# A change to a kernel

A Trainium2 kernel in raw Bass. Each change is traced through the code before it is run; then its result is given, and at the end why.

## The inputs

The reference program's inputs, by name, type and shape:

~~~text
x: float32 [32, 64, 128]
ctx_1024: float32 [32, 64, 128]
mask_Bx1x1xS2_bk0: bool [32, 1, 1, 64]
L0_xattn_Wq: float32 [128, 128]
L0_xattn_Wk: float32 [128, 128]
L0_xattn_Wv: float32 [128, 128]
L0_xattn_Wo: float32 [128, 128]
L0_ffn_router_w: float32 [16, 128]
L0_ffn_router_bias: float32 [16]
L0_ffn_up_proj: float32 [16, 128, 64]
L0_ffn_gate_proj: float32 [16, 128, 64]
L0_ffn_down_proj: float32 [16, 64, 128]
L0_ffn_sh_gate: float32 [128, 128]
L0_ffn_sh_up: float32 [128, 128]
L0_ffn_sh_down: float32 [128, 128]
~~~

## The kernel

This version passes the check below. Parts that the changes do not touch are left out, as marked.

~~~python
from contextlib import ExitStack
import numpy as np
import concourse.bass as bass
from concourse import mybir
F32 = mybir.dt.float32
F32R = mybir.dt.float32r
BF16 = mybir.dt.bfloat16
U8 = mybir.dt.uint8
U32 = mybir.dt.uint32
ALU = mybir.AluOpType
ACT = mybir.ActivationFunctionType
AX_X = mybir.AxisListType.X
P = 128
BATCHES, S, D = 32, 64, 128
HEADS, DK = 16, 8
TOKENS = BATCHES * S
TILES = TOKENS // P
BPT = P // S
HG = HEADS // 2
ROWS = HG * DK
PAIRS = HEADS // 2
DV = DK + 1
PW = 32
EXPERTS, E_DIM = 16, 64
EPAIRS = EXPERTS // 2
UNITS = EPAIRS + 1
GT = 4
GROUPS = TILES // GT
GN = GT * P
PARTS = 3
LN_EPS = 1e-5
W_MOE = 3 * UNITS * P
W_UNIT = 3 * P
W_STEP = W_MOE // TILES
SCORE_SCALE = float(DK) ** 0.5
def build_program(nc, x, ctx_nat, ctx_t, mask_row, mask_col, w_att, router_bias, w_moe, consts, ident_bf,
                  expert_sel, out):
    stack = ExitStack()
    with stack:
        def sb(name, shape, dt=F32):
            return stack.enter_context(nc.sbuf_tensor(name, shape, dt))
        def sem(name):
            return stack.enter_context(nc.semaphore(name))
        consts_sb = sb("consts_sb", [P, P + HG + 2 + EXPERTS])
        ident_sb = consts_sb[:, 0:P]
        hmask_sb = consts_sb[:, P:P + HG]
        half_mask_sb = consts_sb[:, P + HG:P + HG + 2]
        iota_sb = consts_sb[:, P + HG + 2:]
        identb_sb = sb("identb_sb", [P, P], BF16)
        bias_sb = sb("bias_sb", [P, EXPERTS])
        sel_sb = sb("sel_sb", [P, EPAIRS, P], BF16)
        w_att_sb = sb("w_att_sb", [P, 4 * D + EXPERTS])
        wq_sb, wk_sb, wv_sb, wo_sb = (w_att_sb[:, i * D:(i + 1) * D] for i in range(4))
        wr_sb = w_att_sb[:, 4 * D:]
# ... lines 55 to 61 left out
        mix_all = sb("mix_all", [P, TILES, P])
        xt2_hi = sb("xt2_hi", [P, TOKENS], F32R)
        xt2_lo = sb("xt2_lo", [P, TOKENS], F32R)
        comb_t = sb("comb_t", [P, TOKENS], BF16)
        mrow8 = sb("mrow8", [P, TOKENS], U8)
        mcol8 = sb("mcol8", [P, TILES + BATCHES], U8)
        valid_col = sb("valid_col", [P, TILES])
# ... lines 69 to 111 left out
        half_tanh = sb("half_tanh", [P, TILES])
        w_top = sb("w_top", [P, TILES, 2])
        comb = sb("comb", [P, TILES, EXPERTS])
        comb_b = sb("comb_b", [P, TILES, EXPERTS])
        comb3 = sb("comb3", [P, TILES // 2, PARTS, EXPERTS], BF16)
        sig = [sb(f"sig{p}", [P, GN]) for p in range(2)]
        hid_u = [sb(f"hid_u{p}", [P, GN]) for p in range(2)]
        hid = [sb(f"hid{k}", [P, GN]) for k in range(2)] + [cmix_sb[1]]
        hid_hi = [sb(f"hid_hi{k}", [P, GN], F32R) for k in range(3)]
        hid_lo = [sb(f"hid_lo{k}", [P, GN], F32R) for k in range(3)]
        moe_t = cmix_sb[0]
        banks = [stack.enter_context(nc.psum_tensor(f"bank{i}", [P, GN], F32)) for i in range(8)]
        s_x = [sem(f"s_xload{g}") for g in range(GROUPS)]
        s_const = sem("s_const")
        s_mask_col = sem("s_mask_col")
        s_mask_row = sem("s_mask_row")
        s_wproj = sem("s_wproj")
        s_wmoe = sem("s_wmoe")
# ... lines 130 to 172 left out
        s_att = sem("s_att")
        s_at = sem("s_at")
        s_at_sb = sem("s_at_sb")
# ... lines 176 to 194 left out
        s_route = [sem(f"s_route{h}") for h in range(2)]
        s_tanh = sem("s_tanh")
        s_w_top = sem("s_w_top")
        s_comb3 = sem("s_comb3")
        s_comb_zero = sem("s_comb_zero")
        s_ct = sem("s_ct")
        s_ct_sb = sem("s_ct_sb")
        s_gate = sem("s_gate")
        s_up = sem("s_up")
        s_cb = sem("s_cb")
        s_sig = sem("s_sig")
        s_hid_u = sem("s_hid_u")
        s_hid = sem("s_hid")
# ... lines 208 to 223 left out
        at_ps, wo_ps, tail_ps = (bank[:, 0:P] for bank in banks[2:5])
        gate_ps = [banks[5], banks[7]]
        up_ps = [banks[6], banks[0]]
        cb_ps = banks[1:3]
        moe_ps = banks[3]
        yt_ps = banks[4]
        yt_half = [banks[4], banks[1]]
        def bank_bf16(bank):
            return bank[:, :].bitcast(BF16)
        LEAD, TRAIL = -1, 3
        STEPS = 4
        def peel(step, t):
            step(t, t % 2, lambda lag: 0 <= t - lag < TILES)
        def pipeline(eng, step):
            start = TRAIL + 1
            bodies = (TILES - 2 - start) // STEPS
            end = start + bodies * STEPS
            for t in range(LEAD + 1, start):
                peel(step, t)
            with eng.Fori(0, bodies) as i:
                for k in range(STEPS):
                    step(i * STEPS + (start + k), (start + k) % 2, lambda lag: True)
            for t in range(end, TILES):
                peel(step, t)
        def expert_slots(eng, slot, first):
            for m in range(first, UNITS):
                slot(0, m)
            with eng.Fori(0, GROUPS - 1) as i:
                for m in range(UNITS):
                    slot(i + 1, m)
            for m in range(2):
                slot(GROUPS, m)
        def exists(g, m, back=0):
            n = g * UNITS + m - back if isinstance(g, int) else 0
            return 0 <= n < GROUPS * UNITS
        def back_to_buffer(m):
            return {0: 1, 1: 3}.get(m, 2)
        def last_half(h):
            first = (GROUPS - 1) * GT + h * GT // 2
            return slice(first, first + GT // 2)
        def hid_pieces(g, m):
            last_unit = isinstance(g, int) and (g, m) == (GROUPS, 0)
            return [slice(h * GN // 2, (h + 1) * GN // 2) for h in range(2)] if last_unit else [slice(0, GN)]
        def wait_hid(eng, g, m):
            if m == 0:
                eng.wait_ge(s_hid_u, g * UNITS + 1)
            elif m > 0:
                eng.wait_ge(s_hid, g * EPAIRS + m)
            else:
                eng.wait_ge(s_hid, g * EPAIRS + (m + 1))
        def expert_weights(eng, ops, half, written):
            tiles = slice(half * TILES // 2, (half + 1) * TILES // 2)
            shape = [P, TILES // 2, EXPERTS]
            eng.wait_ge(s_w_top, half + 1)
            for k, dst in ((0, comb), (1, comb_b)):
                last = ops.tensor_tensor(dst[:, tiles, :], dst[:, tiles, :], w_top[:, tiles, k:k + 1].broadcast_to(shape),
                                         ALU.mult)
            last.then_inc(written, 1)
            eng.wait_ge(written, 1)
            ops.tensor_tensor(comb[:, tiles, :], comb[:, tiles, :], comb_b[:, tiles, :], ALU.add).then_inc(written, 1)
            eng.wait_ge(written, 2)
            if half == 1:
                eng.wait_ge(s_ct, 1)
            for part in range(PARTS - 1):
                ops.tensor_copy(comb3[:, :, part, :], comb[:, tiles, :]).then_inc(written, 1)
                eng.wait_ge(written, 3 + 2 * part)
                ops.tensor_tensor(comb[:, tiles, :], comb[:, tiles, :], comb3[:, :, part, :],
                                  ALU.subtract).then_inc(written, 1)
                eng.wait_ge(written, 4 + 2 * part)
            ops.tensor_copy(comb3[:, :, PARTS - 1, :], comb[:, tiles, :]).then_inc(s_comb3, 1)
        def w_slice(w, u, kind):
            c = (3 * u + kind) * P
            return w[:, c:c + P]
        block = stack.enter_context(nc.Block())
        @block.sync
        def _(sp):
            sp.dma_start(x_sb[:, 0:GT, :], x_view[:, 0:GT, :]).then_inc(s_x[0], 16)
            sp.dma_start(consts_sb[:, :], consts).then_inc(s_const, 16)
            for p in range(2):
                sp.dma_start(ctxt_sb[p][:, :], ctx_t[:, p * GN:(p + 1) * GN]).then_inc(s_ctxt[p], 16)
                sp.dma_start(ctx_sb[p][:, :, :], ctx_view[:, p * GT:(p + 1) * GT, :]).then_inc(s_ctx[p], 16)
                sp.dma_start(x_sb[:, (p + 1) * GT:(p + 2) * GT, :], x_view[:, (p + 1) * GT:(p + 2) * GT, :]).then_inc(s_x[p + 1], 16)
            sp.dma_start(x_sb[:, 3 * GT:, :], x_view[:, 3 * GT:, :]).then_inc(s_x[3], 16)
            for p in range(2):
                g = p + 2
                sp.wait_ge(s_ctxv, g - 1)
                sp.dma_start(ctx_sb[p][:, :, :], ctx_view[:, g * GT:(g + 1) * GT, :]).then_inc(s_ctx[p], 16)
                sp.wait_ge(s_v, g - 1)
                sp.dma_start(ctxt_sb[p][:, :], ctx_t[:, g * GN:(g + 1) * GN]).then_inc(s_ctxt[p], 16)
            sp.dma_start(w_moe_sb[:, :], w_moe).then_inc(s_wmoe, 16)
            sp.dma_start(sel_sb[:, :, :], expert_sel).then_inc(s_wmoe, 16)
            sp.dma_start(identb_sb[:, :], ident_bf).then_inc(s_wmoe, 16)
            for n in range(GROUPS - 1 + 2):
                sp.wait_ge(s_y, n + 1)
                tiles = slice(n * GT, (n + 1) * GT) if n < GROUPS - 1 else last_half(n - (GROUPS - 1))
                sp.dma_start(out_view[:, tiles, :], x_sb[:, tiles, :]).then_inc(s_out, 16)
            sp.wait_ge(s_out, 16 * (GROUPS + 1))
        @block.gpsimd
        def _(pool):
            nc.gpsimd.memset(half_sb[:, :], 0.5).then_inc(s_half, 1)
            nc.gpsimd.memset(neg_half[:, :], -0.5).then_inc(s_half, 1)
            nc.gpsimd.memset(eps_sb[:, :], LN_EPS).then_inc(s_half, 1)
            for p in range(2):
                nc.gpsimd.memset(v_blk[p][:, :, :, :].rearrange("p b j w -> p (b j w)"), 0.0).then_inc(s_vwide, 1)
# ... lines 328 to 330 left out
            def rstd1_of(g):
                p = g % 2
                pool.wait_ge(s_mv1, g + 1)
                nc.gpsimd.tensor_tensor(veps1[p][:, :], mv1[p][:, :, 1], eps_sb[:, :], ALU.add).then_inc(s_veps1, 1)
                pool.wait_ge(s_veps1, g + 1)
                nc.gpsimd.tensor_tensor(rstd1[p][:, :], veps1[p][:, :], neg_half[:, :], ALU.pow).then_inc(s_rstd1, 1)
# ... lines 337 to 359 left out
                        hmask_sb.rearrange("p (h o) -> p h o", o=1).broadcast_to([P, HG, S]), ALU.mult)
                last.then_inc(s_blk, 1)
            rstd1_of(0)
            nc.gpsimd.memset(comb_t[:, :].bitcast(F32), 0.0).then_inc(s_comb_zero, 1)
            pool.wait_ge(s_const, 16)
            pool.wait_ge(s_ihalf, 1)
            for g in range(GROUPS):
                mix_of(g)
                if g == GROUPS - 2:
                    pool.wait_ge(s_q_sb, 1)
                    pool.wait_ge(s_k_sb, 1)
                    q_block(0, 0, first=True)
# ... lines 372 to 378 left out
            LOW_WEIGHTS = ((0, 1, 2), (3, 4), (5, 6), (7, 8))
# ... lines 380 to 384 left out
            def step(t, p, on):
                if on(-2):
                    q_block(t + 2, p, first=False)
                if on(2):
                    pool.wait_ge(s_mv2, t - 1)
                    nc.gpsimd.tensor_tensor(veps2[p][:, :], mv2[p][:, 1:2], eps_sb[:, 0:1], ALU.add).then_inc(s_veps2, 1)
                    pool.wait_ge(s_veps2, t - 1)
                    nc.gpsimd.tensor_tensor(rstd2[p][:, :], veps2[p][:, :], neg_half[:, 0:1],
                                            ALU.pow).then_inc(s_rstd2, 1)
                    pool.wait_ge(s_rstd2, t - 1)
                    pool.wait_ge(s_nmean2, t - 1)
                    nc.gpsimd.tensor_tensor(bias2[p][:, :], neg_mean2[p][:, :], rstd2[p][:, :], ALU.mult).then_inc(s_bias2, 1)
                if on(-2):
                    k_blocks(t + 2, p)
                elif t - (TILES - 2) < len(LOW_WEIGHTS):
                    for u in LOW_WEIGHTS[t - (TILES - 2)]:
                        low_weights(u)
                if on(2):
                    cols = bass.ds((t - 2) * P, P)
                    pool.wait_ge(s_xt2_hi, t - 1)
                    nc.gpsimd.tensor_tensor(xt2_lo[:, cols], xt2[p][:, :], xt2_hi[:, cols].bitcast(F32),
                                            ALU.subtract).then_inc(s_xt2_lo, 1)
            pipeline(pool, step)
            for t in range(TILES, TILES + TRAIL):
                peel(step, t)
            expert_weights(pool, nc.gpsimd, 1, s_route[1])
        @block.scalar
        def _(act):
            act.dma_start(mcol8[:, :], mask_col).then_inc(s_mask_col, 16)
            act.dma_start(mrow8[:, :], mask_row.broadcast_to([P, TOKENS])).then_inc(s_mask_row, 16)
            act.dma_start(w_att_sb[:, :], w_att).then_inc(s_wproj, 16)
            act.dma_start(bias_sb[:, :], router_bias.broadcast_to([P, EXPERTS])).then_inc(s_wproj, 16)
            def mask_row_of(g):
                nc.scalar.copy(mix_all[:, g * GT:(g + 1) * GT, :].rearrange("p t k -> p (t k)"),
                               mrow8[:, g * GN:(g + 1) * GN]).then_inc(s_mrow, 1)
# ... lines 420 to 422 left out
            def mask_ctx(g):
                act.wait_ge(s_ctx[g % 2], 16 * (g // 2 + 1))
                if g >= 2:
                    act.wait_ge(s_cmix, g - 1)
                for i in range(GT):
                    last = nc.scalar.mul(ctxv_sb[g % 2][:, i, :], ctx_sb[g % 2][:, i, :],
                                         valid_col[:, g * GT + i:g * GT + i + 1])
                last.then_inc(s_ctxv, 1)
# ... lines 431 to 447 left out
            mask_ctx(0)
            def step(t, p, on):
                q = 1 - p
                if isinstance(t, int) and t == TILES - 2:
                    tanh_of(0)
                if on(-1):
                    if isinstance(t, int) and t < 0:
                        act.wait_ge(s_vwide, 2)
                        act.wait_ge(s_vden, 2)
                        act.wait_ge(s_v_sb, 1)
                    elif isinstance(t, int) and t == 0:
                        act.wait_ge(s_v_sb, GROUPS)
                    nc.scalar.copy(v_blk[q][:, :, :, 0:2 * DV].rearrange("p b j w -> p (b j) w"),
                                   v_all[:, bass.ds(t + 1, 1), :, :, :, :].rearrange("p o b j e d -> p (o b j) (e d)"))\
                        .then_inc(s_vblk, 1)
                if on(0):
                    cols = bass.ds(t * W_STEP, W_STEP)
                    nc.scalar.copy(w_hi[:, cols], w_moe_sb[:, cols]).then_inc(s_w_hi, 1)
                def transposed(h):
                    act.wait_ge(s_pt[h], t + 1)
                    nc.scalar.copy(prob_t[p][:, h * GT:(h + 1) * GT, :],
                                   pt_ps[h][:, :].rearrange("p (j q) -> p j q", q=P)).then_inc(s_pt_sb[h], 1)
                def exponentials(g):
                    act.wait_ge(s_sub[g], t + 2)
                    nc.scalar.activation(prob[q][:, g * GN:(g + 1) * GN], prob[q][:, g * GN:(g + 1) * GN], ACT.Exp,
                                         scale=SCORE_SCALE).then_inc(s_exp[g], 1)
                if on(0):
                    transposed(0)
                if on(2):
                    act.wait_ge(s_bias2, t - 1)
                    nc.scalar.activation(xn2[p][:, :], x_sb[:, bass.ds(t - 2, 1), :].rearrange("p o d -> p (o d)"),
                                         ACT.Identity, scale=rstd2[p][:, :], bias=bias2[p][:, :]).then_inc(s_xn2, 1)
                if on(1):
                    act.wait_ge(s_at, t)
                    nc.scalar.copy(att_t[q][:, :], at_ps[:, 0:P]).then_inc(s_at_sb, 1)
                if on(0):
                    transposed(1)
                if on(2):
                    act.wait_ge(s_xt2, t - 1)
                    cols = bass.ds((t - 2) * P, P)
                    nc.scalar.copy(xt2[p][:, :], tail_ps[:, 0:P])
                    nc.scalar.copy(xt2_hi[:, cols], tail_ps[:, 0:P]).then_inc(s_xt2_hi, 1)
                if on(-1):
                    exponentials(0)
                if on(0):
                    act.wait_ge(s_pvt, t + 1)
                    nc.scalar.copy(pvt_sb[:, :], pvt_ps).then_inc(s_pvt_sb, 1)
                if on(-1):
                    exponentials(1)
            def tanh_of(half):
                tiles = slice(half * TILES // 2, (half + 1) * TILES // 2)
                act.wait_ge(s_top_f, (half + 1) * TILES // 2)
                nc.scalar.activation(half_tanh[:, tiles], gap[:, tiles], ACT.Tanh, scale=0.5).then_inc(s_tanh, 1)
            for g in range(GROUPS):
                project(g, g % 2)
            def silu(g, m):
                n, r = g * UNITS + m, m % 2
                act.wait_ge(s_gate, n + 1)
                if exists(g, m, back=2):
                    act.wait_ge(s_hid_u, n - back_to_buffer(m) + 1)
                nc.scalar.activation(sig[r][:, :], gate_ps[r][:, :], ACT.Silu).then_inc(s_sig, 1)
            def high_part(g, m):
                n, k = g * UNITS + m, (m - 1) % 3
                wait_hid(act, g, m - 1)
                if exists(g, m, back=4):
                    act.wait_ge(s_down, n - 3)
                for cols in hid_pieces(g, m):
                    nc.scalar.copy(hid_hi[k][:, cols], hid[k][:, cols]).then_inc(s_hid_hi, 1)
            def weights_to_sbuf(g, bank, columns):
                act.wait_ge(s_ct, g // 2 + 1)
                act.wait_ge(s_comb_zero, 1)
                nc.scalar.copy(comb_t[0:PARTS * EXPERTS, g * GN:(g + 1) * GN], bank_bf16(bank)[0:PARTS * EXPERTS, columns])\
                    .then_inc(s_ct_sb, 1)
            def slot(g, m):
                if m == 2 and exists(g, m, back=UNITS):
                    act.wait_ge(s_down, g * UNITS)
                    nc.scalar.copy(moe_t[:, :], moe_ps[:, :]).then_inc(s_moe_sb, 1)
                if exists(g, m):
                    silu(g, m)
                if exists(g, m, back=1):
                    high_part(g, m)
                if isinstance(g, int) and (g, m) == (0, UNITS - 1):
                    weights_to_sbuf(2, yt_ps, slice(0, GN))
                    weights_to_sbuf(3, yt_ps, slice(GN, 2 * GN))
            act.wait_ge(s_wmoe, 48)
            pipeline(act, step)
            silu(0, 0)
            silu(0, 1)
            peel(step, TILES)
            weights_to_sbuf(0, cb_ps[0], slice(0, GN))
            high_part(0, 1)
            weights_to_sbuf(1, cb_ps[0], slice(GN, 2 * GN))
            slot(0, 2)
            peel(step, TILES + 1)
            slot(0, 3)
# ... lines 543 to 550 left out
        def _(dve):
# ... lines 552 to 589 left out
            for e in range(2):
                rows = slice(e * S, (e + 1) * S)
                nc.vector.tensor_copy(
                    v_all[rows, :, :, :, e, DK].rearrange("p t b j -> p (t b) j"),
                    share_key[rows, :].rearrange("p (c o) -> p c o", o=1).broadcast_to([S, BATCHES, PAIRS])).then_inc(s_vden, 1)
            def top_two(half):
                tiles = slice(half * TILES // 2, (half + 1) * TILES // 2)
                shape = [P, TILES // 2, EXPERTS]
                iota_bc = iota_sb.rearrange("p (o e) -> p o e", o=1).broadcast_to(shape)
                dve.wait_ge(s_top_f, (half + 1) * TILES // 2)
                for k, dst in ((0, comb), (1, comb_b)):
                    nc.vector.tensor_tensor(dst[:, tiles, :], iota_bc, top_f[:, tiles, k:k + 1].broadcast_to(shape),
                                            ALU.is_equal)
                dve.wait_ge(s_tanh, half + 1)
                for k, sign in ((0, -0.5), (1, 0.5)):
                    last = nc.vector.tensor_scalar(w_top[:, tiles, k], half_tanh[:, tiles], sign, 0.5, ALU.mult, ALU.add)
                last.then_inc(s_w_top, 1)
            def step(t, p, on):
                q = 1 - p
# ... lines 609 to 657 left out
                if on(-1):
                    for g in range(2):
# ... lines 660 to 662 left out
                        nc.vector.tensor_tensor(
                            prob[q][:, g * GN:(g + 1) * GN].rearrange("p (h s) -> p h s", s=S),
                            score_ps[g][:, :].rearrange("p (h s) -> p h s", s=S),
                            smax[q][:, g * HG:(g + 1) * HG].rearrange("p (h o) -> p h o", o=1).broadcast_to([P, HG, S]),
                            ALU.subtract).then_inc(s_sub[g], 1)
                if isinstance(t, int) and t == TILES - 1:
                    top_two(0)
                    expert_weights(dve, nc.vector, 0, s_route[0])
            for g in range(GROUPS):
                p = g % 2
                if g == GROUPS - 1:
# ... lines 674 to 695 left out
            def product(g, m):
                n, r = g * UNITS + m, m % 2
                dve.wait_ge(s_sig, n + 1)
                dve.wait_ge(s_up, n + 1)
                dst = hid_u[r] if m > 0 else hid[m % 3]
                nc.vector.tensor_tensor(dst[:, :], sig[r][:, :], up_ps[r][:, :], ALU.mult).then_inc(s_hid_u, 1)
            def low_part(g, m):
                n, k = g * UNITS + m, (m - 1) % 3
                if exists(g, m, back=4):
                    dve.wait_ge(s_down, n - 3)
                for h, cols in enumerate(hid_pieces(g, m)):
                    dve.wait_ge(s_hid_hi, n + h)
                    nc.vector.tensor_tensor(hid_lo[k][:, cols], hid[k][:, cols], hid_hi[k][:, cols].bitcast(F32),
                                            ALU.subtract).then_inc(s_hid_lo, 1)
            def weighted(g, m):
                n, r = g * UNITS + m, m % 2
                dve.wait_ge(s_hid_u, n + 1)
                dve.wait_ge(s_cb, g * EPAIRS + m)
                nc.vector.tensor_tensor(hid[m % 3][:, :], hid_u[r][:, :], cb_ps[r][:, :], ALU.mult).then_inc(s_hid, 1)
            def slot(g, m):
                if exists(g, m):
                    product(g, m)
                if exists(g, m, back=1):
                    low_part(g, m)
                if exists(g, m) and m > 0:
                    weighted(g, m)
                if m == 3 and exists(g, m, back=UNITS):
                    result(g - 1)
# ... lines 724 to 733 left out
            slot(0, 4)
            slot(0, 5)
            top_two(1)
            expert_slots(dve, slot, 6)
            for h in range(2):
                rows = x_sb[:, last_half(h), :]
                dve.wait_ge(s_yt, GROUPS + h)
                nc.vector.tensor_tensor(rows, yt_half[h][:, 0:GN // 2].rearrange("p (t d) -> p t d", d=D), rows,
                                        ALU.add).then_inc(s_y, 1)
        @block.tensor
        def _(pe):
            def keep_busy(products):
                for _ in range(products):
                    nc.tensor.matmul(score_ps[0][:, 0:P], half_sb[:, :], half_sb[:, :], start=True, stop=True)
# ... lines 748 to 791 left out
            def values_as_rows(t):
                pe.wait_ge(s_pvt_sb, t + 1)
                for g in range(2):
                    last = nc.tensor.transpose(pv_ps[:, g * P:(g + 1) * P], pvt_sb[:, g * P:(g + 1) * P], ident_sb)
                last.then_inc(s_pv, 1)
            def attention_transposed(t, p):
                pe.wait_ge(s_att, t + 1)
                nc.tensor.transpose(at_ps, att[p][:, :, :].rearrange("p h d -> p (h d)"), ident_sb).then_inc(s_at, 1)
            def output_projection(t, p):
                pe.wait_ge(s_at_sb, t + 1)
                nc.tensor.matmul(wo_ps, att_t[p][:, :], wo_sb, start=True, stop=True).then_inc(s_wo, 1)
            def norm_transposed(t, p):
                pe.wait_ge(s_xn2, t + 1)
                if not (isinstance(t, int) and t < 1):
                    pe.wait_ge(s_logit_sb, t)
                nc.tensor.transpose(tail_ps, xn2[p][:, :], ident_sb).then_inc(s_xt2, 1)
            def router(t, p):
                pe.wait_ge(s_xt2_hi, t + 1)
                nc.tensor.matmul(tail_ps[:, 0:EXPERTS], xt2[p][:, :], wr_sb, start=True, stop=True).then_inc(s_logit, 1)
            def step(t, p, on):
                q = 1 - p
                once = isinstance(t, int)
                def transposes(h):
                    pe.wait_ge(s_exp[h], t + 1)
                    for j in range(GT):
                        c = (h * GT + j) * P
                        last = nc.tensor.transpose(pt_ps[h][:, j * P:(j + 1) * P], prob[p][:, c:c + P], ident_sb)
                    last.then_inc(s_pt[h], 1)
                def values(h):
                    pe.wait_ge(s_pt_sb[h], t + 1)
                    for c in range(GT):
                        j = h * GT + c
                        for b in range(BPT):
                            last = nc.tensor.matmul(
                                pvt_ps[c * PW:(c + 1) * PW, h * P + b * S:h * P + (b + 1) * S], v_blk[p][:, b, j, :],
                                prob_t[p][:, j, b * S:(b + 1) * S], start=True, stop=True, tile_position=(0, c * PW))
                    return last
                def scores(g):
                    if not (once and t < 0):
                        pe.wait_ge(s_sub[g], t + 1)
                    nc.tensor.matmul(score_ps[g][:, :], q_blk[q][:, g, :, :].rearrange("p b s -> p (b s)"),
                                     k_blk[q][:, g, :, :].rearrange("p h s -> p (h s)"), start=True,
                                     stop=True).then_inc(s_score[g], 1)
                if on(-1):
                    pe.wait_ge(s_blk, t + 2)
                    scores(0)
                else:
                    pe.wait_ge(s_sub[0], TILES)
                    gate(0, 0)
                if on(1):
                    if once and t == 1:
                        pe.wait_ge(s_v_sb, GROUPS)
                    values_as_rows(t - 1)
                if on(0):
                    transposes(0)
                if on(-1):
                    scores(1)
                else:
                    pe.wait_ge(s_sub[1], TILES)
                    up(0, 0)
                if on(1):
                    attention_transposed(t - 1, q)
                if on(0):
                    transposes(1)
                if on(2):
                    norm_transposed(t - 2, p)
                if on(1):
                    output_projection(t - 1, q)
                if on(0):
                    pe.wait_ge(s_vblk, t + 1)
                    values(0)
                    values(1).then_inc(s_pvt, 1)
                if on(2):
                    router(t - 2, p)
            for g in range(GROUPS):
                if g == GROUPS - 1:
                    peel(step, LEAD)
                project(g, g % 2, first=g == 0)
            def three_products(out, w_parts, moving_parts, start, stop):
                (wh, wl), (mh, ml) = w_parts, moving_parts
                for k, (w, moving) in enumerate(((wh, mh), (wh, ml), (wl, mh))):
                    last = nc.tensor.matmul(out, w, moving, start=start and k == 0, stop=stop and k == 2)
                return last
            def sums_as_rows():
                for k in range(GT):
                    last = nc.tensor.transpose(yt_ps[:, k * P:(k + 1) * P], moe_t[:, k * P:(k + 1) * P], ident_sb)
                last.then_inc(s_yt, 1)
            def weights_as_rows(half, bank):
                pe.wait_ge(s_comb3, half + 1)
                for k in range(2 * GT):
                    last = nc.tensor.transpose(bank_bf16(bank)[0:PARTS * EXPERTS, k * P:(k + 1) * P],
                                               comb3[:, k, :, :].rearrange("p k e -> p (k e)"), identb_sb[:, :])
                last.then_inc(s_ct, 1)
            def gate(g, m):
                n, r = g * UNITS + m, m % 2
                if m == 0:
                    pe.wait_ge(s_xt2_lo, g * GT + GT)
                if isinstance(g, int):
                    pe.wait_ge(s_w_lo, m + 1)
                if exists(g, m, back=2):
                    pe.wait_ge(s_sig, n - back_to_buffer(m) + 1)
                three_products(gate_ps[r][:, :], (w_slice(w_hi, m, 0), w_slice(w_lo, m, 0)), x_parts(g),
                               True, True).then_inc(s_gate, 1)
            def up(g, m):
                n, r = g * UNITS + m, m % 2
                if exists(g, m, back=2):
                    pe.wait_ge(s_hid_u, n - back_to_buffer(m) + 1)
                if m >= 3:
                    wait_hid(pe, g, m - 2)
                elif m > 0 and not isinstance(g, int):
                    wait_hid(pe, g, m - 3)
                three_products(up_ps[r][:, :], (w_slice(w_hi, m, 1), w_slice(w_lo, m, 1)), x_parts(g),
                               True, True).then_inc(s_up, 1)
            def token_weights(g, m):
                pe.wait_ge(s_ct_sb, min(m, 2) if isinstance(g, int) else 4)
                nc.tensor.matmul(cb_ps[m % 2][:, :], sel_sb[:, m - 1, :], comb_t[:, bass.ds(g * GN, GN)], start=True,
                                 stop=True).then_inc(s_cb, 1)
            def x_parts(g):
                return xt2_hi[:, bass.ds(g * GN, GN)], xt2_lo[:, bass.ds(g * GN, GN)]
            def slot(g, m):
                if exists(g, m):
                    gate(g, m)
                    up(g, m)
                    if m > 0:
                        token_weights(g, m)
                down(g, m)
                if isinstance(g, int) and (g, m) == (0, UNITS - 1):
                    weights_as_rows(1, yt_ps)
            def down(g, m):
                n = g * UNITS + m
                if exists(g, m, back=2):
                    u = (m - 2) % UNITS
                    if u == 0 and exists(g, m, back=UNITS):
                        pe.wait_ge(s_moe_sb, g)
                    if isinstance(g, int) and (g, m) == (0, 2):
                        pe.wait_ge(s_x1, TILES)
                    for h, cols in enumerate(hid_pieces(g, m - 1)):
                        pe.wait_ge(s_hid_lo, n - 1 + h)
                        last = three_products(moe_ps[:, cols], (w_slice(w_hi, u, 2), w_slice(w_lo, u, 2)),
                                              (hid_hi[u % 3][:, cols], hid_lo[u % 3][:, cols]), u == 0,
                                              u == UNITS - 1 and cols.stop == GN)
                    last.then_inc(s_down, 1)
                    if u == 0 and exists(g, m, back=UNITS):
                        sums_as_rows()
            pipeline(pe, step)
            gate(0, 1)
            values_as_rows(TILES - 1)
            up(0, 1)
            attention_transposed(TILES - 1, 1)
            weights_as_rows(0, cb_ps[0])
            norm_transposed(TILES - 2, 0)
            output_projection(TILES - 1, 1)
            router(TILES - 2, 0)
            gate(0, 2)
            token_weights(0, 1)
            up(0, 2)
            token_weights(0, 2)
            down(0, 2)
            gate(0, 3)
            norm_transposed(TILES - 1, 1)
            up(0, 3)
            token_weights(0, 3)
            down(0, 3)
            router(TILES - 1, 1)
            expert_slots(pe, slot, 4)
            for h in range(2):
                pe.wait_ge(s_moe_sb, GROUPS + h)
                for k in range(GT // 2):
                    c = (h * GT // 2 + k) * P
                    last = nc.tensor.transpose(yt_half[h][:, k * P:(k + 1) * P], moe_t[:, c:c + P], ident_sb)
                last.then_inc(s_yt, 1)
def host_layout(inputs):
# ... lines 964 to 968 left out
    def pairs(w):
        return w.transpose(1, 0, 2).reshape(D, EPAIRS, P)
# ... lines 971 to 974 left out
    w_moe = np.stack([gate, up, down], axis=2).reshape(P, W_MOE)
    w_att = np.concatenate([a["L0_xattn_" + w].T for w in ("Wq", "Wk", "Wv", "Wo")] + [a["L0_ffn_router_w"].T], axis=1)
    ident = np.eye(P, dtype=np.float32)
    head_of_row = (np.arange(P) % ROWS) // DK
    head_mask = (head_of_row[:, None] == np.arange(HG)[None, :]).astype(np.float32)
    expert_of_row = np.arange(PARTS * EXPERTS) % EXPERTS
    expert_of_col = (2 * np.arange(EPAIRS)[:, None] + np.arange(P)[None, :] // E_DIM)
    sel = np.zeros((P, EPAIRS, P), dtype=bool)
    sel[:PARTS * EXPERTS] = expert_of_row[:, None, None] == expert_of_col[None]
    bf16 = mybir.dt.np(BF16)
    half_mask = (np.arange(P)[:, None] // S == np.arange(2)[None, :]).astype(np.float32)
    iota = np.tile(np.arange(EXPERTS, dtype=np.float32), (P, 1))
    return {
        "x": c(a["x"].reshape(TOKENS, D)), "ctx_nat": c(ctx), "ctx_t": c(ctx.T),
        "mask_row": c(mask.reshape(1, TOKENS)),
        "mask_col": c(np.concatenate([mask.reshape(TILES, P).T, np.concatenate([key_rows, key_rows], axis=0)], axis=1)),
        "w_att": c(w_att), "router_bias": c(a["L0_ffn_router_bias"].reshape(1, EXPERTS)), "w_moe": c(w_moe),
        "consts": c(np.concatenate([ident, head_mask, half_mask, iota], axis=1)),
        "ident_bf": ident.astype(bf16), "expert_sel": sel.astype(bf16),
    }
def kernel(**inputs):
    import concourse.bacc as bacc
    from concourse.bass_utils import run_bass_kernel_spmd
    nc = bacc.Bacc("TRN2", target_bir_lowering=False, num_devices=1)
    arrays = host_layout(inputs)
    args = {n: nc.dram_tensor(n, a.shape, mybir.dt.from_np(a.dtype), kind="ExternalInput").ap()
            for n, a in arrays.items()}
    out = nc.dram_tensor("out", (TOKENS, D), F32, kind="ExternalOutput").ap()
    build_program(nc, out=out, **args)
    r = run_bass_kernel_spmd(nc, [arrays], core_ids=[0])
    return r.results[0]["out"].reshape(BATCHES, S, D)
~~~

## The check

Each version is built for the chip and then run in the instruction-level simulator with its race detector on. The run must end, and the outputs must be finite and agree with the reference within bounds. A version can fail by a data race, a semaphore race, a deadlock, NaN or inf, wrong values, a read of memory that it has not written, or a refusal by the build. The simulator fills memory that was never written with NaN and refuses most reads of bytes that still belong to an earlier tile.

## Change 1, to the kernel above

~~~diff
--- before.py
+++ after.py
@@ -4,7 +4,6 @@
 from concourse import mybir
 F32 = mybir.dt.float32
 F32R = mybir.dt.float32r
-BF16 = mybir.dt.bfloat16
 U8 = mybir.dt.uint8
 U32 = mybir.dt.uint32
 ALU = mybir.AluOpType
@@ -27,14 +26,13 @@
 GT = 4
 GROUPS = TILES // GT
 GN = GT * P
-PARTS = 3
+SPREADS = 4
 LN_EPS = 1e-5
 W_MOE = 3 * UNITS * P
 W_UNIT = 3 * P
 W_STEP = W_MOE // TILES
 SCORE_SCALE = float(DK) ** 0.5
-def build_program(nc, x, ctx_nat, ctx_t, mask_row, mask_col, w_att, router_bias, w_moe, consts, ident_bf,
-                  expert_sel, out):
+def build_program(nc, x, ctx_nat, ctx_t, mask_row, mask_col, w_att, router_bias, w_moe, consts, out):
     stack = ExitStack()
     with stack:
         def sb(name, shape, dt=F32):
@@ -46,9 +44,7 @@
         hmask_sb = consts_sb[:, P:P + HG]
         half_mask_sb = consts_sb[:, P + HG:P + HG + 2]
         iota_sb = consts_sb[:, P + HG + 2:]
-        identb_sb = sb("identb_sb", [P, P], BF16)
         bias_sb = sb("bias_sb", [P, EXPERTS])
-        sel_sb = sb("sel_sb", [P, EPAIRS, P], BF16)
         w_att_sb = sb("w_att_sb", [P, 4 * D + EXPERTS])
         wq_sb, wk_sb, wv_sb, wo_sb = (w_att_sb[:, i * D:(i + 1) * D] for i in range(4))
         wr_sb = w_att_sb[:, 4 * D:]
@@ -62,7 +58,7 @@
         mix_all = sb("mix_all", [P, TILES, P])
         xt2_hi = sb("xt2_hi", [P, TOKENS], F32R)
         xt2_lo = sb("xt2_lo", [P, TOKENS], F32R)
-        comb_t = sb("comb_t", [P, TOKENS], BF16)
+        comb_t = [sb(f"comb_t{h}", [P, P]) for h in range(2)]
         mrow8 = sb("mrow8", [P, TOKENS], U8)
         mcol8 = sb("mcol8", [P, TILES + BATCHES], U8)
         valid_col = sb("valid_col", [P, TILES])
@@ -113,13 +109,14 @@
         w_top = sb("w_top", [P, TILES, 2])
         comb = sb("comb", [P, TILES, EXPERTS])
         comb_b = sb("comb_b", [P, TILES, EXPERTS])
-        comb3 = sb("comb3", [P, TILES // 2, PARTS, EXPERTS], BF16)
         sig = [sb(f"sig{p}", [P, GN]) for p in range(2)]
         hid_u = [sb(f"hid_u{p}", [P, GN]) for p in range(2)]
         hid = [sb(f"hid{k}", [P, GN]) for k in range(2)] + [cmix_sb[1]]
         hid_hi = [sb(f"hid_hi{k}", [P, GN], F32R) for k in range(3)]
         hid_lo = [sb(f"hid_lo{k}", [P, GN], F32R) for k in range(3)]
         moe_t = cmix_sb[0]
+        spread = [mix_all[:, k * GT:(k + 1) * GT, :].rearrange("p t k -> p (t k)") for k in range(SPREADS)]
+        w_rows = nc.dram_tensor("w_rows", [2, EXPERTS, TILES // 2, P], F32).ap()
         banks = [stack.enter_context(nc.psum_tensor(f"bank{i}", [P, GN], F32)) for i in range(8)]
         s_x = [sem(f"s_xload{g}") for g in range(GROUPS)]
         s_const = sem("s_const")
@@ -195,13 +192,13 @@
         s_route = [sem(f"s_route{h}") for h in range(2)]
         s_tanh = sem("s_tanh")
         s_w_top = sem("s_w_top")
-        s_comb3 = sem("s_comb3")
-        s_comb_zero = sem("s_comb_zero")
+        s_comb = [sem(f"s_comb{h}") for h in range(2)]
         s_ct = sem("s_ct")
         s_ct_sb = sem("s_ct_sb")
+        s_w_rows = sem("s_w_rows")
+        s_spread = [sem(f"s_spread{k}") for k in range(SPREADS)]
         s_gate = sem("s_gate")
         s_up = sem("s_up")
-        s_cb = sem("s_cb")
         s_sig = sem("s_sig")
         s_hid_u = sem("s_hid_u")
         s_hid = sem("s_hid")
@@ -224,12 +221,10 @@
         at_ps, wo_ps, tail_ps = (bank[:, 0:P] for bank in banks[2:5])
         gate_ps = [banks[5], banks[7]]
         up_ps = [banks[6], banks[0]]
-        cb_ps = banks[1:3]
+        ct_ps = [banks[2][:, 2 * P:3 * P], banks[2][:, 3 * P:]]
         moe_ps = banks[3]
         yt_ps = banks[4]
         yt_half = [banks[4], banks[1]]
-        def bank_bf16(bank):
-            return bank[:, :].bitcast(BF16)
         LEAD, TRAIL = -1, 3
         STEPS = 4
         def peel(step, t):
@@ -271,26 +266,18 @@
                 eng.wait_ge(s_hid, g * EPAIRS + m)
             else:
                 eng.wait_ge(s_hid, g * EPAIRS + (m + 1))
-        def expert_weights(eng, ops, half, written):
-            tiles = slice(half * TILES // 2, (half + 1) * TILES // 2)
-            shape = [P, TILES // 2, EXPERTS]
-            eng.wait_ge(s_w_top, half + 1)
+        def half_tiles(half):
+            return slice(half * TILES // 2, (half + 1) * TILES // 2)
+        def weigh_experts(ops, half):
+            tiles = half_tiles(half)
             for k, dst in ((0, comb), (1, comb_b)):
-                last = ops.tensor_tensor(dst[:, tiles, :], dst[:, tiles, :], w_top[:, tiles, k:k + 1].broadcast_to(shape),
-                                         ALU.mult)
-            last.then_inc(written, 1)
-            eng.wait_ge(written, 1)
-            ops.tensor_tensor(comb[:, tiles, :], comb[:, tiles, :], comb_b[:, tiles, :], ALU.add).then_inc(written, 1)
-            eng.wait_ge(written, 2)
-            if half == 1:
-                eng.wait_ge(s_ct, 1)
-            for part in range(PARTS - 1):
-                ops.tensor_copy(comb3[:, :, part, :], comb[:, tiles, :]).then_inc(written, 1)
-                eng.wait_ge(written, 3 + 2 * part)
-                ops.tensor_tensor(comb[:, tiles, :], comb[:, tiles, :], comb3[:, :, part, :],
-                                  ALU.subtract).then_inc(written, 1)
-                eng.wait_ge(written, 4 + 2 * part)
-            ops.tensor_copy(comb3[:, :, PARTS - 1, :], comb[:, tiles, :]).then_inc(s_comb3, 1)
+                last = ops.tensor_tensor(dst[:, tiles, :], dst[:, tiles, :],
+                                         w_top[:, tiles, k:k + 1].broadcast_to([P, TILES // 2, EXPERTS]), ALU.mult)
+            last.then_inc(s_route[half], 1)
+        def join_experts(eng, ops, half):
+            tiles = half_tiles(half)
+            eng.wait_ge(s_route[half], 1)
+            ops.tensor_tensor(comb[:, tiles, :], comb[:, tiles, :], comb_b[:, tiles, :], ALU.add).then_inc(s_comb[half], 1)
         def w_slice(w, u, kind):
             c = (3 * u + kind) * P
             return w[:, c:c + P]
@@ -311,12 +298,33 @@
                 sp.wait_ge(s_v, g - 1)
                 sp.dma_start(ctxt_sb[p][:, :], ctx_t[:, g * GN:(g + 1) * GN]).then_inc(s_ctxt[p], 16)
             sp.dma_start(w_moe_sb[:, :], w_moe).then_inc(s_wmoe, 16)
-            sp.dma_start(sel_sb[:, :, :], expert_sel).then_inc(s_wmoe, 16)
-            sp.dma_start(identb_sb[:, :], ident_bf).then_inc(s_wmoe, 16)
-            for n in range(GROUPS - 1 + 2):
+            def store_rows(half):
+                sp.wait_ge(s_ct_sb, half + 1)
+                sp.dma_start(w_rows[half].rearrange("e t k -> t e k"), comb_t[half][:, :]).then_inc(s_w_rows, 16)
+            def spread_weights(n):
+                g, pair = divmod(n, EPAIRS)
+                if n >= SPREADS:
+                    sp.wait_ge(s_hid, n - SPREADS + 1)
+                for e in range(2):
+                    rows = w_rows[g // 2, 2 * pair + e, (g % 2) * GT:(g % 2 + 1) * GT, :]
+                    sp.dma_start(spread[n % SPREADS][e * E_DIM:(e + 1) * E_DIM, :],
+                                 rows.rearrange("(o t) k -> o (t k)", o=1).broadcast_to([E_DIM, GN]))\
+                        .then_inc(s_spread[n % SPREADS], 16)
+            def store_result(n):
                 sp.wait_ge(s_y, n + 1)
                 tiles = slice(n * GT, (n + 1) * GT) if n < GROUPS - 1 else last_half(n - (GROUPS - 1))
                 sp.dma_start(out_view[:, tiles, :], x_sb[:, tiles, :]).then_inc(s_out, 16)
+            store_rows(0)
+            sp.wait_ge(s_w_rows, 16)
+            for n in range(GROUPS * EPAIRS):
+                if n == EPAIRS + SPREADS:
+                    store_rows(1)
+                    sp.wait_ge(s_w_rows, 32)
+                spread_weights(n)
+                if n >= EPAIRS and n % EPAIRS == SPREADS + 1:
+                    store_result(n // EPAIRS - 1)
+            for n in range(GROUPS - 1, GROUPS + 1):
+                store_result(n)
             sp.wait_ge(s_out, 16 * (GROUPS + 1))
         @block.gpsimd
         def _(pool):
@@ -360,7 +368,6 @@
                         hmask_sb.rearrange("p (h o) -> p h o", o=1).broadcast_to([P, HG, S]), ALU.mult)
                 last.then_inc(s_blk, 1)
             rstd1_of(0)
-            nc.gpsimd.memset(comb_t[:, :].bitcast(F32), 0.0).then_inc(s_comb_zero, 1)
             pool.wait_ge(s_const, 16)
             pool.wait_ge(s_ihalf, 1)
             for g in range(GROUPS):
@@ -407,7 +414,9 @@
             pipeline(pool, step)
             for t in range(TILES, TILES + TRAIL):
                 peel(step, t)
-            expert_weights(pool, nc.gpsimd, 1, s_route[1])
+            pool.wait_ge(s_w_top, 2)
+            weigh_experts(nc.gpsimd, 1)
+            join_experts(pool, nc.gpsimd, 1)
         @block.scalar
         def _(act):
             act.dma_start(mcol8[:, :], mask_col).then_inc(s_mask_col, 16)
@@ -448,7 +457,7 @@
             mask_ctx(0)
             def step(t, p, on):
                 q = 1 - p
-                if isinstance(t, int) and t == TILES - 2:
+                if isinstance(t, int) and t == TILES - 4:
                     tanh_of(0)
                 if on(-1):
                     if isinstance(t, int) and t < 0:
@@ -494,6 +503,8 @@
                     nc.scalar.copy(pvt_sb[:, :], pvt_ps).then_inc(s_pvt_sb, 1)
                 if on(-1):
                     exponentials(1)
+                if isinstance(t, int) and t == TILES - 1:
+                    weights_to_sbuf(0)
             def tanh_of(half):
                 tiles = slice(half * TILES // 2, (half + 1) * TILES // 2)
                 act.wait_ge(s_top_f, (half + 1) * TILES // 2)
@@ -513,11 +524,9 @@
                     act.wait_ge(s_down, n - 3)
                 for cols in hid_pieces(g, m):
                     nc.scalar.copy(hid_hi[k][:, cols], hid[k][:, cols]).then_inc(s_hid_hi, 1)
-            def weights_to_sbuf(g, bank, columns):
-                act.wait_ge(s_ct, g // 2 + 1)
-                act.wait_ge(s_comb_zero, 1)
-                nc.scalar.copy(comb_t[0:PARTS * EXPERTS, g * GN:(g + 1) * GN], bank_bf16(bank)[0:PARTS * EXPERTS, columns])\
-                    .then_inc(s_ct_sb, 1)
+            def weights_to_sbuf(half):
+                act.wait_ge(s_ct, half + 1)
+                nc.scalar.copy(comb_t[half][:, :], ct_ps[half]).then_inc(s_ct_sb, 1)
             def slot(g, m):
                 if m == 2 and exists(g, m, back=UNITS):
                     act.wait_ge(s_down, g * UNITS)
@@ -527,16 +536,13 @@
                 if exists(g, m, back=1):
                     high_part(g, m)
                 if isinstance(g, int) and (g, m) == (0, UNITS - 1):
-                    weights_to_sbuf(2, yt_ps, slice(0, GN))
-                    weights_to_sbuf(3, yt_ps, slice(GN, 2 * GN))
-            act.wait_ge(s_wmoe, 48)
+                    weights_to_sbuf(1)
+            act.wait_ge(s_wmoe, 16)
             pipeline(act, step)
             silu(0, 0)
             silu(0, 1)
             peel(step, TILES)
-            weights_to_sbuf(0, cb_ps[0], slice(0, GN))
             high_part(0, 1)
-            weights_to_sbuf(1, cb_ps[0], slice(GN, 2 * GN))
             slot(0, 2)
             peel(step, TILES + 1)
             slot(0, 3)
@@ -593,16 +599,18 @@
                     v_all[rows, :, :, :, e, DK].rearrange("p t b j -> p (t b) j"),
                     share_key[rows, :].rearrange("p (c o) -> p c o", o=1).broadcast_to([S, BATCHES, PAIRS])).then_inc(s_vden, 1)
             def top_two(half):
-                tiles = slice(half * TILES // 2, (half + 1) * TILES // 2)
+                tiles = half_tiles(half)
                 shape = [P, TILES // 2, EXPERTS]
                 iota_bc = iota_sb.rearrange("p (o e) -> p o e", o=1).broadcast_to(shape)
                 dve.wait_ge(s_top_f, (half + 1) * TILES // 2)
                 for k, dst in ((0, comb), (1, comb_b)):
                     nc.vector.tensor_tensor(dst[:, tiles, :], iota_bc, top_f[:, tiles, k:k + 1].broadcast_to(shape),
                                             ALU.is_equal)
+            def two_weights(half):
                 dve.wait_ge(s_tanh, half + 1)
                 for k, sign in ((0, -0.5), (1, 0.5)):
-                    last = nc.vector.tensor_scalar(w_top[:, tiles, k], half_tanh[:, tiles], sign, 0.5, ALU.mult, ALU.add)
+                    last = nc.vector.tensor_scalar(w_top[:, half_tiles(half), k], half_tanh[:, half_tiles(half)], sign, 0.5,
+                                                   ALU.mult, ALU.add)
                 last.then_inc(s_w_top, 1)
             def step(t, p, on):
                 q = 1 - p
@@ -665,9 +673,14 @@
                             score_ps[g][:, :].rearrange("p (h s) -> p h s", s=S),
                             smax[q][:, g * HG:(g + 1) * HG].rearrange("p (h o) -> p h o", o=1).broadcast_to([P, HG, S]),
                             ALU.subtract).then_inc(s_sub[g], 1)
-                if isinstance(t, int) and t == TILES - 1:
+                if isinstance(t, int) and t == TILES - 4:
                     top_two(0)
-                    expert_weights(dve, nc.vector, 0, s_route[0])
+                if isinstance(t, int) and t == TILES - 3:
+                    two_weights(0)
+                if isinstance(t, int) and t == TILES - 2:
+                    dve.wait_ge(s_w_top, 1)
+                    weigh_experts(nc.vector, 0)
+                    join_experts(dve, nc.vector, 0)
             for g in range(GROUPS):
                 p = g % 2
                 if g == GROUPS - 1:
@@ -710,8 +723,9 @@
             def weighted(g, m):
                 n, r = g * UNITS + m, m % 2
                 dve.wait_ge(s_hid_u, n + 1)
-                dve.wait_ge(s_cb, g * EPAIRS + m)
-                nc.vector.tensor_tensor(hid[m % 3][:, :], hid_u[r][:, :], cb_ps[r][:, :], ALU.mult).then_inc(s_hid, 1)
+                k, turns = (m - 1) % SPREADS, EPAIRS // SPREADS
+                dve.wait_ge(s_spread[k], (g * turns + (m - 1) // SPREADS + 1) * 32)
+                nc.vector.tensor_tensor(hid[m % 3][:, :], hid_u[r][:, :], spread[k], ALU.mult).then_inc(s_hid, 1)
             def slot(g, m):
                 if exists(g, m):
                     product(g, m)
@@ -734,6 +748,7 @@
             slot(0, 4)
             slot(0, 5)
             top_two(1)
+            two_weights(1)
             expert_slots(dve, slot, 6)
             for h in range(2):
                 rows = x_sb[:, last_half(h), :]
@@ -863,6 +878,8 @@
                     values(1).then_inc(s_pvt, 1)
                 if on(2):
                     router(t - 2, p)
+                if once and t == TILES - 1:
+                    weights_as_rows(0)
             for g in range(GROUPS):
                 if g == GROUPS - 1:
                     peel(step, LEAD)
@@ -876,12 +893,10 @@
                 for k in range(GT):
                     last = nc.tensor.transpose(yt_ps[:, k * P:(k + 1) * P], moe_t[:, k * P:(k + 1) * P], ident_sb)
                 last.then_inc(s_yt, 1)
-            def weights_as_rows(half, bank):
-                pe.wait_ge(s_comb3, half + 1)
-                for k in range(2 * GT):
-                    last = nc.tensor.transpose(bank_bf16(bank)[0:PARTS * EXPERTS, k * P:(k + 1) * P],
-                                               comb3[:, k, :, :].rearrange("p k e -> p (k e)"), identb_sb[:, :])
-                last.then_inc(s_ct, 1)
+            def weights_as_rows(half):
+                pe.wait_ge(s_comb[half], 1)
+                nc.tensor.transpose(ct_ps[half], comb[:, half_tiles(half), :].rearrange("p t e -> p (t e)"),
+                                    ident_sb).then_inc(s_ct, 1)
             def gate(g, m):
                 n, r = g * UNITS + m, m % 2
                 if m == 0:
@@ -896,27 +911,17 @@
                 n, r = g * UNITS + m, m % 2
                 if exists(g, m, back=2):
                     pe.wait_ge(s_hid_u, n - back_to_buffer(m) + 1)
-                if m >= 3:
-                    wait_hid(pe, g, m - 2)
-                elif m > 0 and not isinstance(g, int):
-                    wait_hid(pe, g, m - 3)
                 three_products(up_ps[r][:, :], (w_slice(w_hi, m, 1), w_slice(w_lo, m, 1)), x_parts(g),
                                True, True).then_inc(s_up, 1)
-            def token_weights(g, m):
-                pe.wait_ge(s_ct_sb, min(m, 2) if isinstance(g, int) else 4)
-                nc.tensor.matmul(cb_ps[m % 2][:, :], sel_sb[:, m - 1, :], comb_t[:, bass.ds(g * GN, GN)], start=True,
-                                 stop=True).then_inc(s_cb, 1)
             def x_parts(g):
                 return xt2_hi[:, bass.ds(g * GN, GN)], xt2_lo[:, bass.ds(g * GN, GN)]
             def slot(g, m):
                 if exists(g, m):
                     gate(g, m)
                     up(g, m)
-                    if m > 0:
-                        token_weights(g, m)
                 down(g, m)
                 if isinstance(g, int) and (g, m) == (0, UNITS - 1):
-                    weights_as_rows(1, yt_ps)
+                    weights_as_rows(1)
             def down(g, m):
                 n = g * UNITS + m
                 if exists(g, m, back=2):
@@ -938,19 +943,15 @@
             values_as_rows(TILES - 1)
             up(0, 1)
             attention_transposed(TILES - 1, 1)
-            weights_as_rows(0, cb_ps[0])
             norm_transposed(TILES - 2, 0)
             output_projection(TILES - 1, 1)
             router(TILES - 2, 0)
             gate(0, 2)
-            token_weights(0, 1)
             up(0, 2)
-            token_weights(0, 2)
             down(0, 2)
             gate(0, 3)
             norm_transposed(TILES - 1, 1)
             up(0, 3)
-            token_weights(0, 3)
             down(0, 3)
             router(TILES - 1, 1)
             expert_slots(pe, slot, 4)
@@ -977,11 +978,6 @@
     ident = np.eye(P, dtype=np.float32)
     head_of_row = (np.arange(P) % ROWS) // DK
     head_mask = (head_of_row[:, None] == np.arange(HG)[None, :]).astype(np.float32)
-    expert_of_row = np.arange(PARTS * EXPERTS) % EXPERTS
-    expert_of_col = (2 * np.arange(EPAIRS)[:, None] + np.arange(P)[None, :] // E_DIM)
-    sel = np.zeros((P, EPAIRS, P), dtype=bool)
-    sel[:PARTS * EXPERTS] = expert_of_row[:, None, None] == expert_of_col[None]
-    bf16 = mybir.dt.np(BF16)
     half_mask = (np.arange(P)[:, None] // S == np.arange(2)[None, :]).astype(np.float32)
     iota = np.tile(np.arange(EXPERTS, dtype=np.float32), (P, 1))
     return {
@@ -990,7 +986,6 @@
         "mask_col": c(np.concatenate([mask.reshape(TILES, P).T, np.concatenate([key_rows, key_rows], axis=0)], axis=1)),
         "w_att": c(w_att), "router_bias": c(a["L0_ffn_router_bias"].reshape(1, EXPERTS)), "w_moe": c(w_moe),
         "consts": c(np.concatenate([ident, head_mask, half_mask, iota], axis=1)),
-        "ident_bf": ident.astype(bf16), "expert_sel": sel.astype(bf16),
     }
 def kernel(**inputs):
     import concourse.bacc as bacc
~~~

### Trace

1. The diff, hunk by hunk.
- Constants: `PARTS` and `BF16` go, `SPREADS = 4` comes; `ident_bf` and `expert_sel` leave the signature.
- Buffers: `identb_sb`, `sel_sb` and `comb3` go. `comb_t` becomes two `[P, P]` fp32 tiles. `spread[k]` aliases `mix_all` tiles 4k..4k+3. `w_rows` is DRAM `[2, 16, 8, 128]`.
- Semaphores: `s_comb3`, `s_comb_zero` and `s_cb` go; `s_comb[2]`, `s_w_rows` and `s_spread[4]` come.
- PSUM: `cb_ps` goes; `ct_ps` is bank 2, columns 256..383 and 384..511.
- Helpers: `expert_weights` splits into `weigh_experts` and `join_experts`.
- SP: `store_rows`, `spread_weights`, `store_result` and a loop over 32 units.
- Pool: the memset of `comb_t` goes; half 1 is weighed and joined.
- ACT: `tanh_of(0)` moves to t = 12, `weights_to_sbuf(0)` to the end of t = 15, and `s_wmoe` is waited at 16.
- DVE: half 0 work at t = 12, 13 and 14; `weighted` reads `spread[k]`.
- PE: one fp32 transpose per half; `token_weights` and the `wait_hid` calls in `up` go.
- Host: two arrays go.

2. Space and names. Removed per partition: 256 + 2048 + 4096 + 768 = 7168 bytes; added: 1024. Space shrinks. `step` calls `weights_to_sbuf`, `two_weights` and `weights_as_rows`, which are defined later but before each `pipeline` call. The early `peel(step, LEAD)` has t = -1 and calls none of them.

3. Do the literal tests on t fire? In `pipeline`, start = 4, bodies = (14 - 4)//4 = 2, end = 12. Tiles 12 to 15 are peeled with int t. `TILES - 4` = 12 is the first peeled one, so every new branch is emitted.

4. Half 0 chain. ACT at t = 12 waits `s_top_f` >= 8. With a trail of 3, tiles 0..7 are finished by DVE step 10, if one increment comes per tile (those lines are left out). DVE at 12 writes `comb` and `comb_b`; at 13 it waits `s_tanh` 1 and writes `w_top`; at 14 it waits `s_w_top` 1, which is set by a DVE instruction later than the `is_equal` writes, so these are complete too. The multiplies raise `s_route[0]`, which is awaited before the add; the add raises `s_comb[0]`. PE waits on that at the end of step 15, ACT then waits `s_ct` 1. No engine in this chain waits on a later step of another, so it ends.

5. Half 1 chain. DVE runs `top_two(1)` and `two_weights(1)` after `slot(0, 5)`; Pool waits `s_w_top` 2, then `s_route[1]`, then raises `s_comb[1]`. PE transposes after `down(0, 8)`, ACT copies in its slot (0, 8). Each of `s_comb[h]` has a single increment.

6. Layout. The transpose input is `p (t e)`, so row t*16 + e of `comb_t` holds token column k. The store targets `"e t k -> t e k"`, dims 8, 16, 128, in the same row order. The source is `[128, 128]` and the destination 3-D, 16384 elements each. Does the builder take unequal ranks? The Trainium skill does not say. The blocking is on the DRAM side; the SBUF partition stays in dim 0. The question stays as a small risk.
The spread reads `w_rows[g // 2, 2 * pair + e, ...]`, 4 x 128 = 512 values, broadcast over 64 partitions: rows 0..63 get expert 2*pair, rows 64..127 the next. That matches the removed `expert_of_col`.

7. DRAM order. `sp.wait_ge(s_w_rows, 16)` stands before the first spread, and 32 before n = 12. Units 8..15 are group 1, still half 0; n = 16 is the first read of half 1. The Trainium skill's DMA page requires waiting on the first DMA's completion semaphore before a dependent DMA; both waits do so.

8. `spread` counts. Each n adds 32 to `s_spread[n % 4]`. For g = 0, m = 1 the wait is 32; m = 5: 64; g = 1, m = 1: (2 + 0 + 1)*32 = 96; g = 3, m = 8: (6 + 1 + 1)*32 = 256, and 8 uses times 32 is 256. Can increments of n + 4 meet the wait of n? SP waits `s_hid` >= n - 3 before reuse: for n = 4 it is 1, the product of unit 0, which had itself waited for 32. The same wait protects the read from the overwrite.

9. Who still uses `mix_all` when SP writes it? SP waits `s_ct_sb` 1, which follows PE's wait on `s_comb[0]`, raised by DVE after its step 14 body. Step 14 is the last with `on(-1)`, so score work for tile 15 is before it. Pool blocks for tile 15 precede PE's `s_blk` wait in step 14. Exact readers are in left-out lines; both likely engines are covered.

10. SP as a cycle? At n = 12 it waits `s_ct_sb` 2, with units 0..11 already issued. ACT slot (0, 8) needs only group 0 units, n <= 7. At n = 13 `store_result(0)` waits `s_y` 1, from DVE slot (1, 3), which needs unit index 10. At 21 and 29 likewise. The last two stores are n = 3, 4; five stores give 80 = 16*(GROUPS + 1). It closes.

11. Waits removed from `up`. They kept `cb_ps` from overwrite, and that bank has no PE writer now. `up_ps[r]` keeps `s_hid_u`, `gate_ps[r]` keeps `s_sig`, and `hid_hi`/`hid_lo` keep `s_down`. Bank 1 later serves `yt_half[1]` alone.

12. Bank 2. Before the first `ct_ps` write, `output_projection(14)` waited `s_at_sb` 15, so ACT's read of `at_ps` is over. Next: ACT reads `ct_ps[0]` at the end of its step 15, while PE goes on to `gate(0, 1)`, `values_as_rows(15)`, `up(0, 1)` and `attention_transposed(15, 1)`, which writes `at_ps`, the same bank, other columns. The skill's PSUM page says that a TensorE write and a ScalarE read of one bank and quadrant collide even at disjoint columns.
Is there an order? PE waits `s_att` 16, from DVE after `s_pv`, which follows `s_pvt_sb` 16; ACT raises that just before its `ct_ps` copy. No printed wait places the copy first. If DVE does `product(0, 0)` before its step 16, its wait on `s_sig` 1 follows the copy, since `silu(0, 0)` is later on ACT. Those DVE lines (724 to 733) are left out.

13. How wide is the window? After the ct transpose PE still has three 512-column products in `gate(0, 1)`, two transposes, a DVE round trip and three more products in `up(0, 1)`. ACT's copy is 128 columns and starts once `s_ct` arrives and the `pvt_sb` copy just before it is done. Simultaneous access is unlikely in time, though the printed lines do not exclude an unordered pair.

14. The second `ct_ps` use: ACT's read of `ct_ps[0]` precedes `s_ct_sb` 1, then spreads, DVE `weighted`, `two_weights(1)`, Pool, `s_comb[1]`, PE. Ordered. `at_ps` was last read before `output_projection(15)`.

15. `s_wmoe` at 16: only the `w_moe` load raises it now. The left-out `low_weights` may wait on it; that is not visible.

16. Weighing. Counts, layout, reuse and SP's order all close. The riskiest new access is ACT's read of bank 2 against `attention_transposed(15, 1)`; a bank conflict is possible there, but it depends on left-out DVE order and is separated by much PE work. For `spread`, the line that closes it is `sp.wait_ge(s_hid, n - SPREADS + 1)`. The forecast is a pass, with B as the main alternative.

Verdict before the run: it passes the check (chance of passing: 62 in 100).

### Result

The version failed with a data race.

~~~text
PsumBankConflict: PSUM bank conflict (core 0): PE WRITE(bank2) and the earlier Activation READ(bank2) both use PSUM bank 2, partitions 0-31, and nothing orders them: the earlier instruction is Activation instruction #211 and engine PE is only synchronized with Activation instructions through #210.
Prior Instruction I-919 : ACT TensorCopy wait:S[s_ct]>=1 out=[dt.float32@comb_t0_set:[[128, 128], [1, 128]]] in=[dt.float32@bank2_set+256:[[512, 128], [1, 128]]]  update:S[s_ct_sb]++1
Current Instruction I-2642 :  PE Matmult wait:S[s_att]>=16 out=[dt.float32@bank2_set:[[512, 128], [1, 128]]] in=[dt.float32@consts_sb_set:[[154, 128], [1, 128]], dt.float32@att1_set:[[128, 128], [1, 128]]] start_tensor_calc=True stop_tensor_calc=True is_transpose=True tile_size=(128, 128) tile_position=(0, 0)  update:S[s_at]++1
~~~

## Trying a fix

Step 12 found this pair: ACT #211 is the `ct_ps[0]` copy raising `s_ct_sb`, and PE's `s_att` >= 16 transpose is `attention_transposed(TILES - 1, 1)`, ordered only behind #210. PE must wait for `s_ct_sb` 1 there; no later PE write enters bank 2 unordered.

~~~diff
--- before.py
+++ after.py
@@ -943,4 +943,5 @@
             values_as_rows(TILES - 1)
             up(0, 1)
+            pe.wait_ge(s_ct_sb, 1)
             attention_transposed(TILES - 1, 1)
             norm_transposed(TILES - 2, 0)
~~~

The wait counts the first copy's own increment, so that read ends before PE writes bank 2. It cannot hang: PE raised `s_ct` 1 at the end of step 15, and the copy needs nothing later from PE. The second `s_ct_sb` increment needs `s_ct` 2, which PE raises after this wait. What remains is a fault hidden behind this stop, chiefly in the spread loads over `mix_all`, whose readers are partly left out. A pass is likely. Chance of passing: 86 in 100.

The patched version passed the check.

The pass confirms that the one wait orders the copy's read of bank 2 before the later transpose; the patched version was not run on a chip. It cures the fault and keeps the whole change. It gives up only the freedom of PE to start that transpose while ACT may still be copying. The run brought out no fault behind this one.

## Why change 1 failed

The PSUM page of the Trainium skill decides the case: a TensorE write and a ScalarE read conflict by bank and quadrant, so disjoint columns do not separate them. Before the change, ACT's weight copies for groups 0 and 1 read `banks[1]`, and its last read that the printed lines place in bank 2 before `attention_transposed(TILES - 1, 1)` was the `at_ps` copy that `output_projection` awaits through `s_at_sb`.

On a chip, a real overlap would raise `PSUM_COLLISION` and can give ACT wrong data. The PE work in between makes an overlap unlikely, but nothing forbids it (not run).

The trace in hindsight. Step 12 found the exact pair and wrote "No printed wait places the copy first". Step 13 then set this aside because "Simultaneous access is unlikely in time", and step 16 turned it into a pass. The check asks whether two accesses are ordered, and a distance in time orders nothing. Step 12's possible rescue, a DVE wait on `s_sig` ahead of its step 16, was shown by no printed line, and the message rules it out. The printed end of ACT's step 15 has `.then_inc(s_pvt_sb, 1)` first and `weights_to_sbuf(0)` after it, so the awaited increment comes one instruction too early.

Step 11 is also wrong. It says of `cb_ps` that "that bank has no PE writer now", but `cb_ps` was two banks, `banks[1:3]`. Bank 2 still has PE writers: both `ct_ps` transposes and `attention_transposed`. Step 2 has a slip without effect: `two_weights` is defined before DVE's `step`, not later.

To carry over. When a change moves a PSUM result into a bank that has other uses, each later PE write to the same quadrants of that bank must be ordered after the other engine's last read. A wait at or before that write gives the order if its increment comes from that read or from something ordered after it, also by way of other engines; neither disjoint columns nor intervening work replaces that order.
